# Filler matmuls on the tensor engine before the projection and transposed-score waits of selected late front-phase steps

A Trainium2 kernel in raw Bass, reviewed for correctness before it was run.

## The reference

~~~python
import numpy as np
import jax
import jax.numpy as jnp
def _softmax(x, axis=-1):
    return jax.nn.softmax(x, axis=axis)
def _gelu(x):
    return jax.nn.gelu(x, approximate=True)
def _silu(x):
    return jax.nn.silu(x)
def _sigmoid(x):
    return jax.nn.sigmoid(x)
def _layernorm(x, axis=-1, eps=1e-05):
    m = jnp.mean(x, axis=axis, keepdims=True)
    v = jnp.var(x, axis=axis, keepdims=True)
    return (x - m) / jnp.sqrt(v + eps)
def _scatter_add(tgt, idx, src, axis=0):
    return tgt.at[idx].add(src)
def _segment_sum(src, seg, n):
    return jax.ops.segment_sum(src, seg, n)
kernel_name = 'mk_early_fusion_d1_tok_img1024_r4_339a4b'
def setup_inputs(seed: int=0):
    np.random.seed(seed)
    _w = jnp.asarray
    def _rec_inputs():
        import jax
        import jax.numpy as jnp
        _rk = jax.random.key(seed)
        x = -0.00016672 + 0.999947 * jax.random.normal(jax.random.fold_in(_rk, 1), (64, 3, 96, 96), jnp.float32)
        txt = 0.00140885 + 1.4139 * jax.random.normal(jax.random.fold_in(_rk, 2), (64, 32, 256), jnp.float32)
        return (x, txt)
    x, txt = _rec_inputs()
    def _L0_tok_setup():
        import jax, jax.numpy as jnp
        import numpy as np
        B, C, H, W = (64, 3, 96, 96)
        P = 16
        NP = H // P * (W // P)
        PD = C * P * P
        ED = 256
        NCLS = 1
        def _layernorm(x, g, b, eps=1e-05):
            mu = jnp.mean(x, axis=-1, keepdims=True)
            var = jnp.mean(jnp.square(x - mu), axis=-1, keepdims=True)
            return (x - mu) * jax.lax.rsqrt(var + eps) * g + b
        key = jax.random.key(seed)
        ks = jax.random.split(key, 8)
        x = jax.random.normal(ks[0], (B, C, H, W), dtype=jnp.float32)
        ln1_g = jnp.ones((PD,), jnp.float32)
        ln1_b = jnp.zeros((PD,), jnp.float32)
        W_proj = jax.random.normal(ks[1], (PD, ED), jnp.float32) / np.sqrt(PD)
        b_proj = jnp.zeros((ED,), jnp.float32)
        ln2_g = jnp.ones((ED,), jnp.float32)
        ln2_b = jnp.zeros((ED,), jnp.float32)
        cls_token = jax.random.normal(ks[2], (1, NCLS, ED), jnp.float32)
        pos_emb = jax.random.normal(ks[3], (1, NP + NCLS, ED), jnp.float32)
        return {'x': x, 'ln1_g': ln1_g, 'ln1_b': ln1_b, 'W_proj': W_proj, 'b_proj': b_proj, 'ln2_g': ln2_g, 'ln2_b': ln2_b, 'cls_token': cls_token, 'pos_emb': pos_emb}
    _L0_tok_all = _L0_tok_setup()
    _L0_tok_in = {k: v for k, v in _L0_tok_all.items() if k in ('ln1_g', 'ln1_b', 'W_proj', 'b_proj', 'ln2_g', 'ln2_b', 'cls_token', 'pos_emb')}
    del _L0_tok_all
    def _L0_attn_setup():
        import jax, jax.numpy as jnp
        import numpy as np
        HIDDEN = 256
        N_HEAD = 16
        HEAD_DIM = HIDDEN // N_HEAD
        BATCH = 1
        SEQ = 1024
        THETA = 10000.0
        def _rope_cos_sin(seq_len, head_dim, dtype=jnp.float32):
            inv_freq = 1.0 / THETA ** (jnp.arange(0, head_dim, 2, dtype=dtype) / head_dim)
            t = jnp.arange(seq_len, dtype=dtype)
            freqs = jnp.outer(t, inv_freq)
            return (jnp.cos(freqs), jnp.sin(freqs))
        def _apply_rope(x, cos, sin):
            x2 = x.reshape(*x.shape[:-1], -1, 2)
            x_re, x_im = (x2[..., 0], x2[..., 1])
            c = cos[None, :, None, :]
            s = sin[None, :, None, :]
            out_re = x_re * c - x_im * s
            out_im = x_re * s + x_im * c
            out = jnp.stack([out_re, out_im], axis=-1)
            return out.reshape(x.shape)
        key = jax.random.key(seed)
        kx, kq, kk, kv = jax.random.split(key, 4)
        scale = 1.0 / np.sqrt(HIDDEN)
        return {'x': jax.random.normal(kx, (BATCH, SEQ, HIDDEN), dtype=jnp.float32), 'wq': jax.random.normal(kq, (HIDDEN, HIDDEN), dtype=jnp.float32) * scale, 'wk': jax.random.normal(kk, (HIDDEN, HIDDEN), dtype=jnp.float32) * scale, 'wv': jax.random.normal(kv, (HIDDEN, HIDDEN), dtype=jnp.float32) * scale}
    _L0_attn_all = _L0_attn_setup()
    _L0_attn_in = {k: v for k, v in _L0_attn_all.items() if k in ('wq', 'wk', 'wv')}
    del _L0_attn_all
    def _L0_ffn_setup():
        import jax, jax.numpy as jnp
        import numpy as np
        NUM_EXPERTS = 8
        TOP_K = 2
        MOE_DIM = 512
        def _moe_forward(x, moe_router, moe_w13, moe_w2):
            b, s, d = x.shape
            x_flat = x.reshape(b * s, d)
            router_logits = jnp.einsum('td,de->te', x_flat, moe_router)
            topk_logits, topk_idx = jax.lax.top_k(router_logits, TOP_K)
            topk_weights = jax.nn.softmax(topk_logits, axis=-1).astype(x.dtype)
            tokens = x_flat.shape[0]
            expert_ids = topk_idx.reshape(tokens * TOP_K)
            dispatch_weights = topk_weights.reshape(tokens * TOP_K)
            sort_idx = jnp.argsort(expert_ids, axis=0)
            token_ids = jnp.arange(tokens * TOP_K, dtype=jnp.int32) // TOP_K
            token_ids_sort = token_ids[sort_idx]
            x_sort = x_flat[token_ids_sort]
            w_sort = dispatch_weights[sort_idx].astype(x_flat.dtype)
            group_sizes = jnp.bincount(expert_ids, length=NUM_EXPERTS).astype(jnp.int32)
            w13_out = jax.lax.ragged_dot(x_sort, moe_w13, group_sizes)
            gate, up = jnp.split(w13_out, [MOE_DIM], axis=-1)
            hidden = jax.nn.silu(gate) * up
            out_dispatch = jax.lax.ragged_dot(hidden, moe_w2, group_sizes)
            out_flat = jnp.zeros_like(x_flat).at[token_ids_sort].add(out_dispatch * w_sort[:, None], mode='drop')
            return out_flat.reshape(b, s, d)
        key = jax.random.key(seed)
        k1, k2, k3, k4 = jax.random.split(key, 4)
        B, S, D = (4, 512, 256)
        x = jax.random.normal(k1, (B, S, D), dtype=jnp.float32)
        moe_router = jax.random.normal(k2, (D, NUM_EXPERTS), dtype=jnp.float32) * 0.02
        moe_w13 = jax.random.normal(k3, (NUM_EXPERTS, D, 2 * MOE_DIM), dtype=jnp.float32) * 0.02
        moe_w2 = jax.random.normal(k4, (NUM_EXPERTS, MOE_DIM, D), dtype=jnp.float32) * 0.02
        return {'x': x, 'moe_router': moe_router, 'moe_w13': moe_w13, 'moe_w2': moe_w2}
    _L0_ffn_all = _L0_ffn_setup()
    _L0_ffn_in = {k: v for k, v in _L0_ffn_all.items() if k in ('moe_router', 'moe_w13', 'moe_w2')}
    del _L0_ffn_all
    return {'x': x, 'txt': txt, 'L0_tok_ln1_g': _L0_tok_in['ln1_g'], 'L0_tok_ln1_b': _L0_tok_in['ln1_b'], 'L0_tok_W_proj': _L0_tok_in['W_proj'], 'L0_tok_b_proj': _L0_tok_in['b_proj'], 'L0_tok_ln2_g': _L0_tok_in['ln2_g'], 'L0_tok_ln2_b': _L0_tok_in['ln2_b'], 'L0_tok_cls_token': _L0_tok_in['cls_token'], 'L0_tok_pos_emb': _L0_tok_in['pos_emb'], 'L0_attn_wq': _L0_attn_in['wq'], 'L0_attn_wk': _L0_attn_in['wk'], 'L0_attn_wv': _L0_attn_in['wv'], 'L0_ffn_moe_router': _L0_ffn_in['moe_router'], 'L0_ffn_moe_w13': _L0_ffn_in['moe_w13'], 'L0_ffn_moe_w2': _L0_ffn_in['moe_w2']}
def reference(x, txt, L0_tok_ln1_g, L0_tok_ln1_b, L0_tok_W_proj, L0_tok_b_proj, L0_tok_ln2_g, L0_tok_ln2_b, L0_tok_cls_token, L0_tok_pos_emb, L0_attn_wq, L0_attn_wk, L0_attn_wv, L0_ffn_moe_router, L0_ffn_moe_w13, L0_ffn_moe_w2):
    import jax
    import jax.numpy as jnp
    def _L0_tok_ref(x, ln1_g, ln1_b, W_proj, b_proj, ln2_g, ln2_b, cls_token, pos_emb):
        import jax, jax.numpy as jnp
        import numpy as np
        B, C, H, W = (64, 3, 96, 96)
        P = 16
        NP = H // P * (W // P)
        PD = C * P * P
        ED = 256
        NCLS = 1
        def _layernorm(x, g, b, eps=1e-05):
            mu = jnp.mean(x, axis=-1, keepdims=True)
            var = jnp.mean(jnp.square(x - mu), axis=-1, keepdims=True)
            return (x - mu) * jax.lax.rsqrt(var + eps) * g + b
        b = x.shape[0]
        h, w = (H // P, W // P)
        patches = x.reshape(b, C, h, P, w, P)
        patches = patches.transpose(0, 2, 4, 3, 5, 1).reshape(b, h * w, P * P * C)
        z = _layernorm(patches, ln1_g, ln1_b)
        z = jnp.einsum('bnp,pe->bne', z, W_proj) + b_proj
        z = _layernorm(z, ln2_g, ln2_b)
        cls = jnp.broadcast_to(cls_token, (b, NCLS, ED))
        z = jnp.concatenate([cls, z], axis=1)
        z = z + pos_emb
        return z
    def _L0_attn_ref(x, wq, wk, wv):
        import jax, jax.numpy as jnp
        import numpy as np
        HIDDEN = 256
        N_HEAD = 16
        HEAD_DIM = HIDDEN // N_HEAD
        BATCH = 1
        SEQ = 1024
        THETA = 10000.0
        def _rope_cos_sin(seq_len, head_dim, dtype=jnp.float32):
            inv_freq = 1.0 / THETA ** (jnp.arange(0, head_dim, 2, dtype=dtype) / head_dim)
            t = jnp.arange(seq_len, dtype=dtype)
            freqs = jnp.outer(t, inv_freq)
            return (jnp.cos(freqs), jnp.sin(freqs))
        def _apply_rope(x, cos, sin):
            x2 = x.reshape(*x.shape[:-1], -1, 2)
            x_re, x_im = (x2[..., 0], x2[..., 1])
            c = cos[None, :, None, :]
            s = sin[None, :, None, :]
            out_re = x_re * c - x_im * s
            out_im = x_re * s + x_im * c
            out = jnp.stack([out_re, out_im], axis=-1)
            return out.reshape(x.shape)
        B, S, _ = x.shape
        xq = (x @ wq.T).reshape(B, S, N_HEAD, HEAD_DIM).astype(jnp.float32)
        xk = (x @ wk.T).reshape(B, S, N_HEAD, HEAD_DIM).astype(jnp.float32)
        xv = (x @ wv.T).reshape(B, S, N_HEAD, HEAD_DIM).astype(jnp.float32)
        cos, sin = _rope_cos_sin(S, HEAD_DIM)
        q = _apply_rope(xq, cos, sin)
        k = _apply_rope(xk, cos, sin)
        scores = jnp.einsum('bqhd,bkhd->bhqk', q, k) / jnp.sqrt(jnp.asarray(HEAD_DIM, dtype=q.dtype))
        attn = jax.nn.softmax(scores, axis=-1)
        out = jnp.einsum('bhqk,bkhd->bqhd', attn, xv)
        return out.reshape(B, S, N_HEAD * HEAD_DIM)
    def _L0_ffn_ref(x, moe_router, moe_w13, moe_w2):
        import jax, jax.numpy as jnp
        import numpy as np
        NUM_EXPERTS = 8
        TOP_K = 2
        MOE_DIM = 512
        def _moe_forward(x, moe_router, moe_w13, moe_w2):
            b, s, d = x.shape
            x_flat = x.reshape(b * s, d)
            router_logits = jnp.einsum('td,de->te', x_flat, moe_router)
            topk_logits, topk_idx = jax.lax.top_k(router_logits, TOP_K)
            topk_weights = jax.nn.softmax(topk_logits, axis=-1).astype(x.dtype)
            tokens = x_flat.shape[0]
            expert_ids = topk_idx.reshape(tokens * TOP_K)
            dispatch_weights = topk_weights.reshape(tokens * TOP_K)
            sort_idx = jnp.argsort(expert_ids, axis=0)
            token_ids = jnp.arange(tokens * TOP_K, dtype=jnp.int32) // TOP_K
            token_ids_sort = token_ids[sort_idx]
            x_sort = x_flat[token_ids_sort]
            w_sort = dispatch_weights[sort_idx].astype(x_flat.dtype)
            group_sizes = jnp.bincount(expert_ids, length=NUM_EXPERTS).astype(jnp.int32)
            w13_out = jax.lax.ragged_dot(x_sort, moe_w13, group_sizes)
            gate, up = jnp.split(w13_out, [MOE_DIM], axis=-1)
            hidden = jax.nn.silu(gate) * up
            out_dispatch = jax.lax.ragged_dot(hidden, moe_w2, group_sizes)
            out_flat = jnp.zeros_like(x_flat).at[token_ids_sort].add(out_dispatch * w_sort[:, None], mode='drop')
            return out_flat.reshape(b, s, d)
        return _moe_forward(x, moe_router, moe_w13, moe_w2)
    h = _L0_tok_ref(x, L0_tok_ln1_g, L0_tok_ln1_b, L0_tok_W_proj, L0_tok_b_proj, L0_tok_ln2_g, L0_tok_ln2_b, L0_tok_cls_token, L0_tok_pos_emb)
    h = jnp.concatenate([h, txt], axis=1)
    h = h + _L0_attn_ref(_layernorm(h, axis=-1), L0_attn_wq, L0_attn_wk, L0_attn_wv)
    h = h + _L0_ffn_ref(_layernorm(h, axis=-1), L0_ffn_moe_router, L0_ffn_moe_w13, L0_ffn_moe_w2)
    return h
_drawn_inputs = setup_inputs
def setup_inputs(seed=0):
    import zlib
    import numpy as np
    out = dict(_drawn_inputs(seed))
    spreads = {'L0_tok_ln1_g': (1.0, 0.2),
     'L0_tok_ln1_b': (0.0, 0.1),
     'L0_tok_b_proj': (0.0, 0.1),
     'L0_tok_ln2_g': (1.0, 0.2),
     'L0_tok_ln2_b': (0.0, 0.1)}
    factors = {'L0_ffn_moe_router': 5.618, 'L0_ffn_moe_w13': 4.814, 'L0_ffn_moe_w2': 4.801}
    for name, (base, spread) in spreads.items():
        noise = np.random.default_rng([zlib.crc32(name.encode()), seed]).standard_normal(out[name].shape)
        drawn = base * np.exp(spread * noise) if base else spread * noise
        out[name] = jnp.asarray(drawn.astype(out[name].dtype))
    for name, factor in factors.items():
        out[name] = (out[name] * factor).astype(out[name].dtype)
    return out
~~~

## The kernel before

This version passed the check below.

Parts that the change does not touch are left out, as marked.

~~~python
from contextlib import ExitStack
import math
import numpy as np
import concourse.bass as bass
from concourse import mybir
BATCH, CHANNELS, IMAGE, PATCH = 64, 3, 96, 16
GRID = IMAGE // PATCH
PATCHES = GRID * GRID
DIM, TEXT = 256, 32
SEQ = 1 + PATCHES + TEXT
TOKENS = BATCH * SEQ
PATCH_DIM = CHANNELS * PATCH * PATCH
HEADS, HEAD_DIM = 16, 16
EXPERTS, HIDDEN, TOP_K = 8, 512, 2
EPS = 1e-5
P = 128
NT = BATCH * PATCHES // P
KT = PATCH_DIM // P
KD = DIM // P
KH = HIDDEN // P
PAD = 32
CH = HEADS * PAD // P
TILES_MOE = (TOKENS * TOP_K + EXPERTS * (P - 1)) // P
SPARES = 4
SPARE = SPARES * P
BANK = 512
W_EXPERT = KD * 2 * HIDDEN + KH * DIM
G = -(-TOKENS // P)
RING = 6 * SEQ
O_RING = 3 * P
V_RING, VB_RING = 3, 5
W_CHUNK = 512
CHUNKS = EXPERTS * W_EXPERT // W_CHUNK
PART = 1024
PARTS = EXPERTS * W_EXPERT // PART
PART_BUFS = 3
POS = 160
TXT_PARTS = [0, 12, 36, 64]
TXT_STEP = [None, 1, 9]
LAST_STEP = BATCH + 9
AHEAD = 20
MERGE = BATCH + 2
DEPTH = 4
GROUP = 5
RUN = 15
RUNS = -(-G // RUN)
assert RUN * P <= 2 ** 11 and AHEAD % GROUP == 0 and G % GROUP == 0 and RUN % GROUP == 0
PLACED = 2 * G // GROUP
PLACED_AHEAD = 2 * AHEAD // GROUP
TILES_AHEAD = (AHEAD * P * TOP_K - EXPERTS * (P - 1)) // P + 1
TILES_LATER = TILES_MOE - TILES_AHEAD
RUNS_AHEAD = -(-AHEAD // RUN)
COUNT_AT = 400
OUTSIDE = 1000.0 * P
CHUNK_FROM = 17
WARM = 12
SPARE_STEP = 2
PART_FROM = 3
EARLY = [-10, -9, -8, -7, -6, -5]
EARLIEST = len(EARLY)
def build(nc, patches, txt, ln1_g, ln1_b, w_proj, b_proj, ln2_g, ln2_b, cls_token, pos_emb,
          cls_place,
          wqkv, router, experts_w, ident, rope, prefix, out):
    fp32, i32, fp16, bf16 = mybir.dt.float32, mybir.dt.int32, mybir.dt.float16, mybir.dt.bfloat16
    ALU, ACT, AX = mybir.AluOpType, mybir.ActivationFunctionType, mybir.AxisListType
    ctx = ExitStack()
    with ctx:
        def sb(name, shape, dt=fp32):
            return ctx.enter_context(nc.sbuf_tensor(name, shape, dt))
        def sem(name):
            return ctx.enter_context(nc.semaphore(name))
        pos_rows = nc.dram_tensor("pos_rows", (POS, DIM), fp32).ap()
        h_rows = nc.dram_tensor("h_rows", (TOKENS, DIM), fp32).ap()
        xn_rows = nc.dram_tensor("xn_rows", (TOKENS + SPARE, DIM + EXPERTS), fp32).ap()
        bank = [ctx.enter_context(nc.psum_tensor(f"bank{i}", [P, BANK], fp32)) for i in range(4, 8)]
        quad = ctx.enter_context(nc.psum_tensor("quad", [P, 4, BANK], fp32))
        b4, b5, b6, b7 = bank
        idt = sb("idt", [P, P])
        eps_pow = sb("eps_pow", [P, 1])
        wqkv_hi, wqkv_lo = (sb(f"wqkv_{x}", [P, KD, 3 * DIM], fp16) for x in ("hi", "lo"))
        w_hi, w_lo = (sb(f"w_{x}", [P, EXPERTS * W_EXPERT], fp16) for x in ("hi", "lo"))
        scale = sb("scale", [P, 2])
        unscale = sb("unscale", [P, 2])
        up_scale, y_scale = sb("up_scale", [P, 1]), sb("y_scale", [P, 1])
        router_sb = sb("router_sb", [P, KD, EXPERTS])
        prefix_sb = sb("prefix_sb", [P, P])
        ones = sb("ones", [P, P])
# ... lines 88 to 97 left out
        def front():
            with ExitStack() as st:
                def tb(name, shape, dt=fp32):
                    return st.enter_context(nc.sbuf_tensor(name, shape, dt))
# ... lines 102 to 131 left out
                st4, mv4, ve4, rs4 = tb("st4", [P, 6]), ring("mv4", [P, 2]), tb("ve4", [P, 1]), ring("rs4", [P, 1])
                x_hi, x_lo = ring("fx_hi", [P, KD, P], fp16), ring("fx_lo", [P, KD, P], fp16)
                rot, qk = tb("rot", [P, 2, 2 * HEADS, HEAD_DIM]), tb("qk", [P, 2 * HEADS, HEAD_DIM])
                qT, kE, kO = (tb(n, [P, 2, RING]) for n in ("qT", "kE", "kO"))
# ... lines 136 to 140 left out
                denom = tb("denom", [P, HEADS])
                xn2T = tb("xn2T", [P, KD, P])
                w_raw = ring("w_raw", [P, W_CHUNK], n=3)
                names = """wg_more sel_more ones_set pow_set consts_in bias_in gain_in qkv_in rope_in router_in pos_in pos_added cls_in cls_added
# ... lines 145 to 190 left out
                LATER = G - AHEAD
                PHASE = [(0, AHEAD), (AHEAD, G)]
# ... lines 193 to 231 left out
                REV, FIRST_CHOICE, SECOND_CHOICE, GAPS, GATES, COUNT, RANK, NUMBERS, SLOTS = 40, 45, 48, 49, 50, 51, 52, 53, 54
                LANES = {55: range(0, 2), 56: range(2, 4), 58: range(4, 6), 60: range(6, 8)}
                IN_TILES = {59: range(0, 2), 60: range(2, 4), 61: range(4, 8)}
                NUMBERED = {60: range(0, 2), 61: range(2, 4), 62: range(4, 8)}
                TABLE, BEHIND = 62, 63
                U_CHOICE, U_SECOND, U_COUNT, U_GATES, U_BASES, U_SPREAD, U_SLOTS = 8, 9, 10, 11, 12, 13, 14
                U_LANES = {15 + k: range(8 + k, 9 + k) for k in range(6)}
                U_IN_TILES = {15 + k: range(2 * k, 2 * k + 2) for k in range(7)}
                U_NUMBERED = {16 + k: range(2 * k, 2 * k + 2) for k in range(7)}
                U_PLACED = {18 + k: range(2 * k, 2 * k + 2) for k in range(7)}
                U_PASSED, U_EXPERTS, U_FOUND, U_BEHIND = 22, 23, 25, 26
# ... lines 243 to 256 left out
                ZM = {k: n for n, k in enumerate(mm_step)}
                START = mm_step[0] - 2
                assert mm_step[EARLIEST] > 2 and all(mm_step[n] <= first[need[n]] - 9 for n in range(NT))
                XL = {mm_step[n] - (2 if n < EARLIEST else 5): n for n in range(2, NT)}
# ... lines 261 to 264 left out
                SCALE_STEP = START + PART_FROM + PARTS
                PEAK_STEP = SCALE_STEP + 1
                QKV_STEP = START + 3
# ... lines 268 to 281 left out
                for b in range(BATCH):
                    oT_saved.append(oT_saved[-1] + len(pieces(SEQ * b, SEQ, O_RING)))
                    vb_count[b] = vb_count.get(b - VB_RING, 0) + 1 + (tile_of(SEQ * b) != tile_of(SEQ * b + SEQ - 1))
                def segments(n):
                    at = P * n
# ... lines 287 to 292 left out
                for n in range(NT):
                    z_count[n] = z_count.get(n - 2, 0) + len(list(segments(n)))
                def upper(ap):
                    return ap[:, :, :].bitcast(bf16)
                ORDER = [(c, j) for c in range(2) for j in range(2)]
# ... lines 298 to 302 left out
                def logits_at(t):
                    return b5[:, KD * P:KD * P + EXPERTS] if t < MERGE else b4[:, 0:EXPERTS]
                def turned_bank(t):
                    return b5 if t < MERGE else b4
# ... lines 307 to 315 left out
                N = TILES_MOE
# ... lines 317 to 377 left out
                def experts_act(act):
                    def step(t):
# ... lines 380 to 388 left out
                        if on:
# ... lines 390 to 392 left out
                            if has(-2):
                                act.wait_ge(d["hid_ready"], n - 1)
                            nc.scalar.activation(silu[q], quad[:, 2 * q, :], ACT.Silu, scale=unscale[:, 1:2]).then_inc(d["silu_ready"], 1)
                        n, q, half, on, has = part(t)
                        if on:
# ... lines 398 to 404 left out
                def experts_dve(dve):
                    def step(t):
# ... lines 407 to 414 left out
                        if on:
# ... lines 416 to 419 left out
                            if has(-2):
                                dve.wait_ge(d["hid_hi_ready"], n - 1)
                                dve.wait_ge(d["hid_lo_ready"], n - 1)
                            nc.vector.scalar_tensor_tensor(out=hid[q], in0=quad[:, 2 * q + 1, :], scalar=up_scale[:, :], in1=silu[q],
                                                           op0=ALU.mult, op1=ALU.mult).then_inc(d["hid_ready"], 1)
                        n, q, half, on, has = part(t)
# ... lines 426 to 451 left out
                def experts_pe(pe):
                    def terms(dst, hi, lo, chunks, col, width):
                        for k in range(chunks):
                            for m, (x, w) in enumerate(((hi, w_hi), (hi, w_lo), (lo, w_hi))):
                                last = nc.tensor.matmul(dst, x[:, k, :], w[:, bass.ds(col + k * (2 * width if width == HIDDEN else width), width)],
                                                        start=(k == 0 and m == 0), stop=(k == chunks - 1 and m == 2))
                        return last
# ... lines 459 to 465 left out
                    def up(t):
                        n, q, half, on, has = part(t)
                        if on:
# ... lines 469 to 474 left out
                            if has(-2):
                                pe.wait_ge(d["hid_ready"], n - 1)
                            terms(quad[:, 2 * q, :], x_hi[q], x_lo[q], KD, expert[n] * W_EXPERT, HIDDEN).then_inc(d["gate_mm"], 1)
                            terms(quad[:, 2 * q + 1, :], x_hi[q], x_lo[q], KD, expert[n] * W_EXPERT + HIDDEN,
                                  HIDDEN).then_inc(d["up_mm"], 1)
# ... lines 480 to 507 left out
                with nc.Block() as block:
# ... lines 509 to 790 left out
                    def _(dve):
# ... lines 792 to 967 left out
                        def step(t):
                            if 0 <= t < BATCH:
# ... lines 970 to 975 left out
                                nc.vector.tensor_reduce(nm_src[b % 2][:, :].rearrange("p (g j) -> p g j", g=4)[:, :, 0:4],
                                                        quad[0:SEQ, :, 0:4 * SEQ].rearrange("p g (j k) -> p g j k", k=SEQ),
                                                        AX.X, ALU.max, negate=True).then_inc(s["max_ready"], 1)
                            if t == PEAK_STEP:
                                peak_of(1, quad[:, 3, 4 * SEQ:4 * SEQ + P])
                            if t in BT:
                                g = BT[t]
# ... lines 983 to 990 left out
                                nc.vector.tensor_tensor(att[0:r, :].rearrange("p (n d) -> p n d", d=HEAD_DIM), o[:, :, 0:HEAD_DIM],
                                                        denom[0:r, :, None].broadcast_to([r, HEADS, HEAD_DIM]), ALU.mult).then_inc(s["att_ready"], 1)
                            for n in chunk_step.get(t - 1, ()):
                                dve.wait_ge(w_in[n % 3], 16 * (n // 3 + 1))
                                dve.wait_ge(s["w_hi_ready"], n + 1)
# ... lines 996 to 1004 left out
                            if t in XT:
# ... lines 1006 to 1010 left out
                                if g >= 2:
                                    dve.wait_ge(s["v_mm"], g - 1)
                                nc.vector.tensor_tensor(x_lo[g % 2][:, :, 0:r], b5[:, 0:KD * P].rearrange("p (c n) -> p c n", c=KD)[:, :, 0:r],
                                                        x_hi[g % 2][:, :, 0:r], ALU.subtract).then_inc(s["x_lo_ready"], 1)
                            if t in PJ:
# ... lines 1016 to 1070 left out
                            if t == QKV_STEP - 1:
                                dve.wait_ge(s["qkv_in"], 16)
                                own_max(0, wqkv_sb, AX.XY, apply_absolute_value=True)
                            if t == QKV_STEP:
                                peak_of(0, b5[:, DIM:DIM + P])
# ... lines 1076 to 1078 left out
                            if t in part_step:
                                n = part_step[t]
                                dve.wait_ge(part_in[n % PART_BUFS], 16 * (n // PART_BUFS + 1))
                                nc.vector.tensor_reduce(largest[:, n:n + 1], w_part[n % PART_BUFS], AX.X, ALU.max,
                                                        apply_absolute_value=True).then_inc(s["part_max"], 1)
                            if t == SCALE_STEP:
                                dve.wait_ge(s["part_max"], PARTS)
# ... lines 1086 to 1105 left out
                            if t == SLOTS:
                                dve.wait_ge(s["consts"], 5 + RUNS)
                                slots(0)
                            for n in LANES.get(t, ()):
                                mark_lanes(n)
                            for n in IN_TILES.get(t, ()):
                                mark_tiles(n, in_tile_ahead[n], 0, 0, TILES_AHEAD)
                            if t == TABLE:
# ... lines 1114 to 1128 left out
                        def route(u):
# ... lines 1130 to 1142 left out
                            if u == U_SLOTS:
                                slots(1)
                            for n in U_LANES.get(u, ()):
                                mark_lanes(n)
                            for n in U_IN_TILES.get(u, ()):
                                mark_tiles(n, in_tile_later[n], 1, TILES_AHEAD, TILES_MOE)
                            if u == U_PASSED:
# ... lines 1150 to 1158 left out
                    def _(act):
# ... lines 1160 to 1174 left out
                        def qkv_high():
                            act.wait_ge(s["qkv_scaled"], 1)
                            nc.scalar.activation(wqkv_hi[:, :, :], wqkv_sb, ACT.Copy, scale=scale[:, 0:1]).then_inc(s["qkv_hi"], 1)
                            act.wait_ge(s["rope_in"], 16)
                            nc.scalar.activation(rope_sb[:, :, :, :], rope_sb[:, :, :, :], ACT.Copy, scale=unscale[:, 0:1]).then_inc(s["rope_scaled"], 1)
# ... lines 1180 to 1195 left out
                        def step(t):
                            if t in XT:
# ... lines 1198 to 1202 left out
                                if g >= 2:
                                    act.wait_ge(s["v_mm"], g - 1)
                                evac(x_hi[g % 2][:, :, 0:r], chunks(b5[:, 0:KD * P], KD)[:, :, 0:r], s["x_hi_ready"])
                            if t in LG:
                                g = LG[t]
                                r = rows[g]
                                act.wait_ge(s["xn2_turned"], g + 1)
                                if g >= 1:
                                    act.wait_ge(s["logits_mm"], g)
                                evac(xn2T[:, :, 0:r], chunks(turned_bank(t)[:, KD * P:2 * KD * P], KD)[:, :, 0:r], s["xn2T_ready"])
                            if t in QT:
                                g = QT[t]
# ... lines 1215 to 1243 left out
                            if 0 <= b < BATCH:
                                act.wait_ge(s["st_mm"], b + 1)
                                if b >= 2:
                                    act.wait_ge(s["o_mm"], b - 1)
                                nc.scalar.activation(probs[b % 2][0:SEQ, :, :], quad[0:SEQ, :, 0:4 * SEQ], ACT.Exp,
                                                     scale=HEAD_DIM ** -0.5).then_inc(s["probs_ready"], 1)
                            b = t - 3
# ... lines 1251 to 1281 left out
                            if t + 1 in ZM and ZM[t + 1] < EARLIEST:
                                n = ZM[t + 1]
                                act.wait_ge(s["xT0_turned"], n + 1)
                                if n >= 2:
                                    act.wait_ge(s["z_mm"], n - 1)
                                evac(xT[n % 2][:, 0:384], quad[:, 2 * (n % 2), 0:384], s["xT0_ready"])
                                act.wait_ge(s["xT1_turned"], n + 1)
                                evac(xT[n % 2][:, 384:768], quad[:, 2 * (n % 2) + 1, 0:384], s["xT1_ready"])
                            if t + 2 in ZM and ZM[t + 2] >= EARLIEST:
                                n = ZM[t + 2]
                                act.wait_ge(s["xT0_turned"], n + 1)
                                act.wait_ge(s["z_mm"], n - 1)
                                evac(xT[n % 2][:, 0:384], b4[:, 0:384], s["xT0_ready"])
                            if t + 1 in ZM and ZM[t + 1] >= EARLIEST:
                                n = ZM[t + 1]
                                act.wait_ge(s["xT1_turned"], n + 1)
                                evac(xT[n % 2][:, 384:768], b4[:, 0:384], s["xT1_ready"])
                            if t >= 0:
                                norm_patches(t)
                            if t == GAPS:
                                open_gates()
                            for n in chunk_step.get(t, ()):
                                act.wait_ge(w_in[n % 3], 16 * (n // 3 + 1))
                                if n == 0:
                                    act.wait_ge(s["scales_ready"], 1)
                                evac(w_hi[:, n * W_CHUNK:(n + 1) * W_CHUNK], w_raw[n % 3][:, :], s["w_hi_ready"], scale=scale[:, 1:2])
                        each(step)
                        experts_step = experts_act(act)
                        experts_step(-1)
                        def drain(u):
                            if MERGE + u < LAST_STEP:
                                step(MERGE + u)
                        def late_logits(u):
                            t = MERGE + u - 1
                            if t >= MERGE and t in LG:
                                save_logits(t)
                        merged(experts_step, drain, late_logits)
                    @block.tensor
                    def _(pe):
                        def turn(dst, src, r, signal):
                            for c in range(src.shape[1] // P):
                                to = nc.tensor.transpose(dst[:, c * P:c * P + r], src[:, c * P:(c + 1) * P], idt[0:r, 0:r])
                            to.then_inc(signal, 1)
                        def project(dst, g, cols):
                            r = rows[g]
                            for k in range(KD):
                                for m, (x, w) in enumerate(((x_hi, wqkv_hi), (x_hi, wqkv_lo), (x_lo, wqkv_hi))):
                                    to = nc.tensor.matmul(dst, x[g % 2][:, k, 0:r], w[:, k, cols], start=(k == 0 and m == 0), stop=(k == KD - 1 and m == 2))
                            return to
                        pe.wait_ge(s["ones_set"], 1)
                        for i in range(WARM):
                            nc.tensor.matmul(b6[:, 0:P], ones[:, :], ones[:, :], start=True, stop=True)
                        pe.wait_ge(s["consts_in"], 64)
                        pe.wait_ge(s["ones_set"], 2)
                        for k in range(KT):
                            pe.wait_ge(s[("wg_ready", "wg_more")[k % 2]], k // 2 + 1)
                            to = nc.tensor.matmul(b4[:, 0:DIM], mean_ones[:, :], wg[:, k, :], start=(k == 0), stop=(k == KT - 1))
                        to.then_inc(s["col_mm"], 1)
                        pe.wait_ge(s["wide_ready"], KT)
                        for k in range(KT):
                            to = nc.tensor.matmul(b5[:, 0:DIM], b1_wide[:, k, :], wp[:, k, :], start=(k == 0), stop=(k == KT - 1))
                        to.then_inc(s["bias_mm"], 1)
                        def spread_peaks(dst):
                            nc.tensor.matmul(dst, ones[:, :], peaks, start=True, stop=True).then_inc(s["peak_mm"], 1)
                        def add_places(a):
                            hi = PHASE[a][1]
                            pe.wait_ge(s["chosen"], a + 1)
                            if a == 0:
                                pe.wait_ge(s["z_ready"], NT)
                                pe.wait_ge(s["rot_ready"], upto(PJ, RANK))
                            else:
                                pe.wait_ge(s["logits_saved"], G)
                            ranks = b4[:, 0:G * EXPERTS].rearrange("p (b g e) -> p b g e", g=GROUP, e=EXPERTS)
                            groups = hi // GROUP
                            nc.tensor.matmul(b4[:, 0:hi * EXPERTS], prefix_h, both[:, 0:hi, :].rearrange("p g e -> p (g e)"),
                                             start=True, stop=False, skip_group_check=True)
                            for b in range(groups - 1):
                                at = (b + 1) * GROUP
                                nc.tensor.matmul(b4[:, at * EXPERTS:hi * EXPERTS].rearrange("p (g e) -> p g e", e=EXPERTS), ones_h,
                                                 in_group[:, b, None, :].broadcast_to([P, hi - at, EXPERTS]), start=False, stop=False, skip_group_check=True)
                            for m in range(GROUP - 1):
                                nc.tensor.matmul(ranks[:, 0:groups, m + 1:, :], ones_h,
                                                 both_groups[:, 0:groups, m, None, :].broadcast_to([P, groups, GROUP - 1 - m, EXPERTS]),
                                                 start=False, stop=(m == GROUP - 2), skip_group_check=True)
                            for b in range(groups):
                                to = nc.tensor.matmul(b4[:, COUNT_AT:COUNT_AT + EXPERTS], ones_h, in_group[:, b, :], start=(b == 0), stop=(b == groups - 1),
                                                      skip_group_check=True)
                            to.then_inc(s["place_mm"], 1)
                        def place(n, of, width, groups, done):
# ... lines 1371 to 1374 left out
                            for g in range(GROUP):
                                to = nc.tensor.matmul(b4[:, run * width:(run + 1) * width], at_lane[n][:, g, :], of[:, g, :],
                                                      start=(b.start == run * RUN and j == 0 and g == 0),
                                                      stop=((b.stop == groups * GROUP or b.stop % RUN == 0) and j == 1 and g == GROUP - 1))
                            to.then_inc(s["placed"], 1)
                        def back_turn(t):
                            if t in BT:
# ... lines 1382 to 1387 left out
                                for cc in range(CH):
                                    to = nc.tensor.transpose(b7[0:r, cc * P:(cc + 1) * P], oT[:, cc, at:at + r], idt[:, :])
                                to.then_inc(s["o_turned"], 1)
                        def banks_read(t):
# ... lines 1392 to 1397 left out
                        def turn_normed(t):
                            if t in LG:
                                g = LG[t]
                                pe.wait_ge(s["xn2_ready"], g + 1)
                                turn(turned_bank(t)[:, KD * P:2 * KD * P], xn2[g % 2][0:rows[g], :], rows[g], s["xn2_turned"])
                        def logits_of(t):
                            if t in LG:
                                g = LG[t]
                                r = rows[g]
                                if g == 0:
                                    pe.wait_ge(s["router_in"], 32)
                                for k in range(KD):
                                    to = nc.tensor.matmul(logits_at(t)[0:r, :], xn2T[:, k, 0:r], router_sb[:, k, :], start=(k == 0), stop=(k == KD - 1))
                                to.then_inc(s["logits_mm"], 1)
                        def weigh_values(t):
                            b = t - 3
                            if 0 <= b < BATCH:
# ... lines 1415 to 1422 left out
                                for cc in range(CH):
                                    for x in range(4):
                                        n = 4 * cc + x
                                        c, g, odd = n // 8, n % 8 // 2, n % 2
                                        j = 2 * c + odd
                                        to = nc.tensor.matmul(b7[PAD * x:PAD * (x + 1), cc * SEQ:(cc + 1) * SEQ], vb[b % VB_RING][0:SEQ, n, :],
                                                              probs[b % 2][0:SEQ, g, j * SEQ:(j + 1) * SEQ], start=True, stop=True)
                                to.then_inc(s["o_mm"], 1)
                        def turn_tokens(t):
# ... lines 1432 to 1439 left out
                        def step(t):
                            b = t
                            if 0 <= b < BATCH:
# ... lines 1443 to 1447 left out
                                    pe.wait_ge(s["probs_ready"], b - 2)
                                pe.wait_ge(s["qk_saved"], saved[tile_of(SEQ * b + SEQ - 1) + 1])
                                if t == PEAK_STEP:
                                    pe.wait_ge(s["own_max"], 2)
                                    spread_peaks(quad[:, 3, 4 * SEQ:4 * SEQ + P])
                                at = SEQ * b % RING
                                high = slice(2 * at + 1, 2 * (at + SEQ), 2)
                                for j, (c, odd) in enumerate(ORDER):
                                    for g in range(4):
                                        band = slice(PAD * g, PAD * (g + 1))
                                        to = nc.tensor.matmul(quad[0:SEQ, g, j * SEQ:(j + 1) * SEQ], upper(qT)[band, c, high],
                                                              upper((kE, kO)[odd])[band, c, high], start=True, stop=True)
                                to.then_inc(s["s_mm"], 1)
                            back_turn(t)
                            if t == QKV_STEP:
                                pe.wait_ge(s["own_max"], 1)
                                pe.wait_ge(s["bias_ready"], 1)
                                spread_peaks(b5[:, DIM:DIM + P])
                            if t in LG and t not in XT:
                                banks_read(t)
                            if t >= 0:
                                turn_tokens(t)
                            turn_normed(t)
                            if t in QT:
                                g = QT[t]
                                r = rows[g]
                                pe.wait_ge(s["q_added"], g + 1)
                                pe.wait_ge(s["k_added"], g + 1)
                                pe.wait_ge(s["qk_saved"], saved[g])
                                if batches(t - 2):
                                    pe.wait_ge(s["nm_saved"], batches(t - 2))
                                if g == 0:
                                    pe.wait_ge(s["z_ready"], upto(ZM, t - 1))
                                turn(b6, qk[0:r, :, :].rearrange("p n d -> p (n d)"), r, s["qk_turned"])
                            if t in PJ:
                                g = PJ[t]
                                r = rows[g]
                                if g == 0:
                                    pe.wait_ge(s["qkv_lo"], 1)
                                pe.wait_ge(s["x_hi_ready"], g + 1)
                                pe.wait_ge(s["x_lo_ready"], g + 1)
                                if g >= 1:
                                    pe.wait_ge(s["rot_ready"], g)
                                if t > RANK:
                                    pe.wait_ge(s["rank_ready"], 1)
                                if upto(ZM, t) > EARLIEST:
                                    pe.wait_ge(s["z_ready"], upto(ZM, t))
                                if upto(ZM, t + 1) > EARLIEST:
                                    pe.wait_ge(s["xT0_ready"], upto(ZM, t + 1))
                                project(b4[0:r, :], g, slice(0, 2 * DIM)).then_inc(s["qk_mm"], 1)
                            if t < 0:
                                turn_tokens(t)
                            if t in ZM and ZM[t] >= EARLIEST:
                                n = ZM[t]
                                pe.wait_ge(s["xT0_ready"], n + 1)
                                pe.wait_ge(s["xT1_ready"], n + 1)
                                for k in range(KT // 2):
                                    nc.tensor.matmul(b4[:, 0:DIM], xT[n % 2][:, k * P:(k + 1) * P], wc[:, k, :], start=(k == 0), stop=False)
                            if t == RANK:
                                add_places(0)
                            b = t - 2
                            if 0 <= b < BATCH:
                                pe.wait_ge(s["max_ready"], batches(t))
                                pe.wait_ge(s["nm_saved"], b + 1)
                                if b >= 1:
                                    pe.wait_ge(s["probs_ready"], b)
                                if b == 0:
                                    pe.wait_ge(s["sel_set"], 1)
                                if t == PEAK_STEP:
                                    pe.wait_ge(s["peak_ready"], 2)
                                at = SEQ * b % RING
                                for j, (c, odd) in enumerate(ORDER):
                                    for g in range(4):
                                        band = slice(PAD * g, PAD * (g + 1))
                                        nc.tensor.matmul(quad[0:SEQ, g, j * SEQ:(j + 1) * SEQ], (kE, kO)[odd][band, c, at:at + SEQ],
                                                         qT[band, c, at:at + SEQ], start=True, stop=False)
                                    for g in range(4):
                                        band = slice(PAD * g, PAD * (g + 1))
                                        to = nc.tensor.matmul(quad[0:SEQ, g, j * SEQ:(j + 1) * SEQ], sel[band, j, :], nm[b % 2][band, :],
                                                              start=False, stop=True)
                                to.then_inc(s["st_mm"], 1)
                            if t in ZM and ZM[t] >= EARLIEST:
                                n = ZM[t]
                                for k in range(KT // 2, KT):
                                    to = nc.tensor.matmul(b4[:, 0:DIM], xT[n % 2][:, k * P:(k + 1) * P], wc[:, k, :], start=False, stop=(k == KT - 1))
                                to.then_inc(s["z_mm"], 1)
                            weigh_values(t)
                            b = t - 1
                            if 0 <= b < BATCH:
                                pe.wait_ge(s["max_ready"], b + 1)
                                pe.wait_ge(s["qk_saved"], saved[upto(QT, t)])
                                if b >= 1:
                                    pe.wait_ge(s["nm_saved"], b)
                                nc.tensor.transpose(b6[:, 0:SEQ], nm_src[b % 2][:, :], idt[0:SEQ, 0:SEQ]).then_inc(s["nm_turned"], 1)
                            if t in PJ or t in LG:
                                if upto(XT, t):
                                    pe.wait_ge(s["x_lo_ready"], upto(XT, t))
                                if upto(PJ, t - 1):
                                    pe.wait_ge(s["v_ready"], upto(PJ, t - 1))
                                if upto(LG, t - 1):
                                    pe.wait_ge(s["logits_saved"], upto(LG, t - 1))
                                if upto(LG, t):
# ... lines 1550 to 1554 left out
                            if t + 1 in ZM and ZM[t + 1] < EARLIEST:
                                n = ZM[t + 1]
                                pe.wait_ge(x_in[n % 2], 16 * (n // 2 + 1))
                                if n >= 2:
                                    pe.wait_ge(s["xT1_ready"], n - 1)
                                turn(quad[:, 2 * (n % 2), :], xt[n % 2][:, 0:384], P, s["xT0_turned"])
                                turn(quad[:, 2 * (n % 2) + 1, :], xt[n % 2][:, 384:768], P, s["xT1_turned"])
                            if t in ZM and ZM[t] < EARLIEST:
                                n = ZM[t]
# ... lines 1564 to 1569 left out
                                for k in range(KT):
                                    to = nc.tensor.matmul(z_bank(n)[:, 0:DIM], xT[n % 2][:, k * P:(k + 1) * P], wc[:, k, :], start=(k == 0), stop=(k == KT - 1))
                                to.then_inc(s["z_mm"], 1)
                            if t == TABLE:
# ... lines 1574 to 1605 left out
                        def route(u):
                            if u == U_GATES:
                                add_places(1)
                            for n in U_PLACED.get(u, ()):
                                if n == 0:
                                    pe.wait_ge(s["rank_ready"], 2)
# ... lines 1612 to 1614 left out
def kernel(**inputs):
# ... lines 1616 to 1618 left out
    N, PT = GRID, PATCH
# ... lines 1620 to 1628 left out
    pos = a["L0_tok_pos_emb"].reshape(1 + PATCHES, DIM)
    w13 = a["L0_ffn_moe_w13"].reshape(EXPERTS, KD, P, 2 * HIDDEN).transpose(2, 0, 1, 3).reshape(P, EXPERTS, -1)
    w2 = a["L0_ffn_moe_w2"].reshape(EXPERTS, KH, P, DIM).transpose(2, 0, 1, 3).reshape(P, EXPERTS, -1)
    experts_w = np.concatenate([w13, w2], axis=2).reshape(P, -1)
    arrays = dict(
# ... lines 1634 to 1636 left out
        cls_token=a["L0_tok_cls_token"].reshape(1, DIM), pos_emb=np.tile(pos[1:], (5, 1))[:POS], cls_place=pos[:1],
# ... lines 1638 to 1643 left out
    for name, x in arrays.items():
        x = np.ascontiguousarray(x)
        sent[f"in_{name}"] = x
        args[name] = nc.dram_tensor(f"in_{name}", x.shape, mybir.dt.from_np(x.dtype), kind="ExternalInput").ap()
    out = nc.dram_tensor("out", (TOKENS + SPARE, DIM), mybir.dt.float32, kind="ExternalOutput").ap()
# ... lines 1649 to 1652 left out
~~~

## The change

The change keeps the tensor engine busy in the late steps of the front phase, where it would otherwise idle while other engines finish, so that its clock stays at the full rate. A helper `fill(n)` issues n dummy 128-column fp16 matmuls on the already loaded `wqkv_hi` weights. They write to columns 384 to 511 of the first `quad` bank, which the score matrices leave unused. Two tables give the number of fillers per step, ahead of the projection wait and ahead of the transposed-score wait.

~~~diff
--- before.py
+++ after.py
@@ -39,8 +39,10 @@
 TXT_STEP = [None, 1, 9]
 LAST_STEP = BATCH + 9
 AHEAD = 20
 MERGE = BATCH + 2
+FILL_PROJECT = {53: 22}
+FILL_SCORES = {51: 8, 52: 8, 59: 12, 60: 10, 61: 18, 62: 18, 63: 16, 64: 16}
 DEPTH = 4
 GROUP = 5
 RUN = 15
 RUNS = -(-G // RUN)
@@ -1327,8 +1329,11 @@
                             for k in range(KD):
                                 for m, (x, w) in enumerate(((x_hi, wqkv_hi), (x_hi, wqkv_lo), (x_lo, wqkv_hi))):
                                     to = nc.tensor.matmul(dst, x[g % 2][:, k, 0:r], w[:, k, cols], start=(k == 0 and m == 0), stop=(k == KD - 1 and m == 2))
                             return to
+                        def fill(n):
+                            for i in range(n):
+                                nc.tensor.matmul(quad[:, 0, 384:512], wqkv_hi[:, i % KD, 0:P], wqkv_hi[:, i % KD, P:2 * P], start=True, stop=True)
                         pe.wait_ge(s["ones_set"], 1)
                         for i in range(WARM):
                             nc.tensor.matmul(b6[:, 0:P], ones[:, :], ones[:, :], start=True, stop=True)
                         pe.wait_ge(s["consts_in"], 64)
@@ -1483,8 +1488,9 @@
                                 g = PJ[t]
                                 r = rows[g]
                                 if g == 0:
                                     pe.wait_ge(s["qkv_lo"], 1)
+                                fill(FILL_PROJECT.get(t, 0))
                                 pe.wait_ge(s["x_hi_ready"], g + 1)
                                 pe.wait_ge(s["x_lo_ready"], g + 1)
                                 if g >= 1:
                                     pe.wait_ge(s["rot_ready"], g)
@@ -1506,8 +1512,9 @@
                             if t == RANK:
                                 add_places(0)
                             b = t - 2
                             if 0 <= b < BATCH:
+                                fill(FILL_SCORES.get(t, 0))
                                 pe.wait_ge(s["max_ready"], batches(t))
                                 pe.wait_ge(s["nm_saved"], b + 1)
                                 if b >= 1:
                                     pe.wait_ge(s["probs_ready"], b)
~~~

## The check

The check is the build for the chip, then a run in the instruction-level simulator with its race detector on. The run must end, and the outputs must be finite and agree with the reference within bounds. The ways it can end:

A. it passes
B. a data race: two accesses to the same memory (SBUF, PSUM or DRAM) that nothing orders, a PSUM bank conflict among them
C. a semaphore race: a wait that different increments can meet, or an increment or clear that is not ordered with a wait and can change what the wait sees
D. deadlock or hang: instructions wait on each other for ever, whether the build finds the cycle, the simulator stops, or the run times out
E. NaN or inf turns up in an output or on the way
F. wrong values: finite, but they differ from the reference by more than the check allows
G. a read of memory that was never written or still holds another tile's data, or an access out of bounds
H. the build refuses the kernel: no space, an operand or instruction that the hardware rules do not allow, or a check of the builder such as low-precision accumulation
I. the chip stops the program with an error

## The review, before the run

**Operands and shapes.** `wqkv_hi[:, i % KD, 0:P]` and `[..., P:2 * P]` are [128, 128] fp16 slices inside 3*DIM = 768 columns. The output is 128 fp32 columns inside one 512-column bank. `wqkv_hi` was scaled near `QKV_STEP` and used by earlier projections, so by step 51 it is written and nothing rewrites it in the code shown. Safe.

**Values.** SEQ = 1 + 36 + 32 = 69, so scores occupy columns 0 to 275 of each `quad` bank. The fillers write 384 to 511, so no score byte is touched. `PEAK_STEP` uses bank 3, columns 276 to 403. The expert phase later writes whole banks with its own `start=True`. Safe.

**Accumulation bits.** Each filler is `start=True, stop=True` and clears bits across bank 0. The S matmuls are complete in themselves. The transposed-score groups open only after the `FILL_SCORES` call and close before any later fill. The b4 accumulation that is open within steps in `ZM` is in another bank. Safe.

**Semaphores.** `fill` neither increments nor waits, so all counts stay as before. No deadlock or semaphore race follows.

**Bank ownership of quad[0].** This is the place that deserves the least trust. At step t the PE writes S for batch t and signals `s_mm`. DVE then reads `quad[0:SEQ, :, 0:4 * SEQ]` in `tensor_reduce` and increments `max_ready`. That read covers bank 0, partitions 0 to 68, so quadrants 0 to 2. The fillers write bank 0 on all 128 partitions.

`fill(FILL_SCORES.get(t, 0))` stands immediately before `pe.wait_ge(s["max_ready"], batches(t))`, the wait that would order the PE behind this read. At t = 61, for example, 18 fillers issue after the PE has signalled S of batch 61, with nothing shown that waits for max of batch 61. In a step whose projection waits for an `x_lo_ready` produced in the same step, DVE order would cover the maximum. That cannot cover every listed step.

At t = 53, `fill(22)` precedes even the `x_hi_ready` and `x_lo_ready` waits. The earlier waits shown in that step (`qk_saved` and `probs_ready` for `b - 2` among them) concern older work and do not imply `max_ready` of 54.

At t = 64 there is no S batch, so the guard `probs_ready >= b - 2` is skipped. ACT may still be in `Exp` of batch 61, whose transposed scores were written in step 63. The wait `probs_ready >= 62` comes only after the ten-... sixteen fillers of that step. This is a second unordered pair, PE write against ACT read of bank 0.

Disjoint columns do not help. The Trainium skill's PSUM page says that two engines on the same bank and 32-partition quadrant collide even at disjoint columns, and that the hardware does not arbitrate. The idle time being filled is largely the time in which DVE reads the scores, so the overlap is real as well as unordered.

**How the old code treated this.** It waits by bank, not by column. At `PEAK_STEP` it waits for `peak_ready` before writing columns 0 to 275, although the peak is at 276 and above. At `QKV_STEP` it waits for `bias_ready` on b5 columns 0 to 255 before writing 256 to 383. The fillers break that discipline for `quad[0]`.

**Other engines and buffers.** The fillers write no SBUF or DRAM, and their PE-to-PE overwrites are in order. No NaN can arise in data that is consumed.

The way it could pass is that omitted lines order the maxima and the exponentials ahead of every filler, or that the detector compares bytes only. The existing bank-level waits argue against the second.

Chances: A 14%, B 80%, C 1%, D 1%, E 1%, F 1%, G 1%, H 1%, I 0%.

Forecast: B

## The result

The version failed with a data race.

~~~text
PsumBankConflict: PSUM bank conflict (core 0): DVE READ(quad) and the earlier PE WRITE(quad) both use PSUM bank 4, partitions 0-31, and nothing orders them: the earlier instruction is PE instruction #4192 and engine DVE is only synchronized with PE instructions through #4176. Two engines may not access one 2048-byte PSUM bank within the same 32-partition quadrant at the same time, reads included and whether or not their bytes overlap (here partitions 0-127 on PE and 0-68 on DVE): the bank is one single-ported RAM per partition and the hardware does not arbitrate. On trn2 the NEFF runs to completion and NRT reports TRAINIUM_NC_ERROR_TYPE_PSUM_COLLISION (NRT_EXEC_COMPLETED_WITH_ERR, code 1004), a colliding read can return corrupted data and a colliding Activation or DVE write is mostly dropped; measured for every pairing of a PE write, an Activation read or write and a DVE read or write in one block, clean across quadrants and across banks. Order the two with a semaphore wait, or put them on different banks. (neuron-cc's scheduler fences such pairs, in a pass concourse does not run; Tile serializes the accesses to each PSUM bank.)
Prior Instruction I-15686 :  PE Matmult out=[dt.float32@quad_set+384:[[2048, 128], [1, 128]]] in=[dt.float16@wqkv_hi_set+896:[[1536, 128], [1, 128]], dt.float16@wqkv_hi_set+768:[[1536, 128], [1, 128]]] start_tensor_calc=True stop_tensor_calc=True tile_size=(128, 128) tile_position=(0, 0) 
Current Instruction I-5599 : DVE TensorReduce wait:S[f_nm_turned]>=50 out=[dt.float32@nm_src1_set:[[128, 69], [32, 4], [1, 4]]] in=[dt.float32@quad_set:[[2048, 69], [512, 4], [69, 4], [1, 69]]] op=AluOpType.max axis=AxisListType.X negate=True  update:S[f_max_ready]++1
~~~

## The repair

A later version passed the same check. Against the failing version:

~~~diff
--- before.py
+++ after.py
@@ -34,20 +34,20 @@
 PART = 1024
 PARTS = EXPERTS * W_EXPERT // PART
 PART_BUFS = 3
 POS = 160
 TXT_PARTS = [0, 12, 36, 64]
 TXT_STEP = [None, 1, 9]
 LAST_STEP = BATCH + 9
 AHEAD = 20
 MERGE = BATCH + 2
-FILL_PROJECT = {53: 22}
-FILL_SCORES = {51: 8, 52: 8, 59: 12, 60: 10, 61: 18, 62: 18, 63: 16, 64: 16}
+FILL_PROJECT = {53: 12}
+FILL_SCORES = {51: 4, 59: 6, 60: 6, 61: 9, 62: 9, 63: 8, 64: 8}
 DEPTH = 4
 GROUP = 5
 RUN = 15
 RUNS = -(-G // RUN)
 assert RUN * P <= 2 ** 11 and AHEAD % GROUP == 0 and G % GROUP == 0 and RUN % GROUP == 0
 PLACED = 2 * G // GROUP
 PLACED_AHEAD = 2 * AHEAD // GROUP
 TILES_AHEAD = (AHEAD * P * TOP_K - EXPERTS * (P - 1)) // P + 1
 TILES_LATER = TILES_MOE - TILES_AHEAD
@@ -1324,21 +1324,33 @@
                             for c in range(src.shape[1] // P):
                                 to = nc.tensor.transpose(dst[:, c * P:c * P + r], src[:, c * P:(c + 1) * P], idt[0:r, 0:r])
                             to.then_inc(signal, 1)
                         def project(dst, g, cols):
                             r = rows[g]
                             for k in range(KD):
                                 for m, (x, w) in enumerate(((x_hi, wqkv_hi), (x_hi, wqkv_lo), (x_lo, wqkv_hi))):
                                     to = nc.tensor.matmul(dst, x[g % 2][:, k, 0:r], w[:, k, cols], start=(k == 0 and m == 0), stop=(k == KD - 1 and m == 2))
                             return to
-                        def fill(n):
+                        def fill(t, n):
+                            if not n:
+                                return
+                            dst = b6
+                            if t < 3:
+                                dst = b7
+                                pe.wait_ge(s["z_ready"], 5)
+                            elif t in QT:
+                                dst = b7
+                                assert t not in BT
+                                pe.wait_ge(s["oT_ready"], oT_saved[t - 3])
+                            else:
+                                pe.wait_ge(s["nm_saved"], t - 1)
                             for i in range(n):
-                                nc.tensor.matmul(quad[:, 0, 384:512], wqkv_hi[:, i % KD, 0:P], wqkv_hi[:, i % KD, P:2 * P], start=True, stop=True)
+                                nc.tensor.matmul(dst[:, 0:DIM], wqkv_hi[:, i % KD, 0:P], wqkv_hi[:, i % KD, P:P + DIM], start=True, stop=True)
                         pe.wait_ge(s["ones_set"], 1)
                         for i in range(WARM):
                             nc.tensor.matmul(b6[:, 0:P], ones[:, :], ones[:, :], start=True, stop=True)
                         pe.wait_ge(s["consts_in"], 64)
                         pe.wait_ge(s["ones_set"], 2)
                         for k in range(KT):
                             pe.wait_ge(s[("wg_ready", "wg_more")[k % 2]], k // 2 + 1)
                             to = nc.tensor.matmul(b4[:, 0:DIM], mean_ones[:, :], wg[:, k, :], start=(k == 0), stop=(k == KT - 1))
                         to.then_inc(s["col_mm"], 1)
@@ -1483,19 +1495,19 @@
                                     pe.wait_ge(s["nm_saved"], batches(t - 2))
                                 if g == 0:
                                     pe.wait_ge(s["z_ready"], upto(ZM, t - 1))
                                 turn(b6, qk[0:r, :, :].rearrange("p n d -> p (n d)"), r, s["qk_turned"])
                             if t in PJ:
                                 g = PJ[t]
                                 r = rows[g]
                                 if g == 0:
                                     pe.wait_ge(s["qkv_lo"], 1)
-                                fill(FILL_PROJECT.get(t, 0))
+                                fill(t, FILL_PROJECT.get(t, 0))
                                 pe.wait_ge(s["x_hi_ready"], g + 1)
                                 pe.wait_ge(s["x_lo_ready"], g + 1)
                                 if g >= 1:
                                     pe.wait_ge(s["rot_ready"], g)
                                 if t > RANK:
                                     pe.wait_ge(s["rank_ready"], 1)
                                 if upto(ZM, t) > EARLIEST:
                                     pe.wait_ge(s["z_ready"], upto(ZM, t))
                                 if upto(ZM, t + 1) > EARLIEST:
@@ -1507,21 +1519,21 @@
                                 n = ZM[t]
                                 pe.wait_ge(s["xT0_ready"], n + 1)
                                 pe.wait_ge(s["xT1_ready"], n + 1)
                                 for k in range(KT // 2):
                                     nc.tensor.matmul(b4[:, 0:DIM], xT[n % 2][:, k * P:(k + 1) * P], wc[:, k, :], start=(k == 0), stop=False)
                             if t == RANK:
                                 add_places(0)
                             b = t - 2
                             if 0 <= b < BATCH:
-                                fill(FILL_SCORES.get(t, 0))
+                                pe.wait_ge(s["nm_saved"], b + 1)
+                                fill(t, FILL_SCORES.get(t, 0))
                                 pe.wait_ge(s["max_ready"], batches(t))
-                                pe.wait_ge(s["nm_saved"], b + 1)
                                 if b >= 1:
                                     pe.wait_ge(s["probs_ready"], b)
                                 if b == 0:
                                     pe.wait_ge(s["sel_set"], 1)
                                 if t == PEAK_STEP:
                                     pe.wait_ge(s["peak_ready"], 2)
                                 at = SEQ * b % RING
                                 for j, (c, odd) in enumerate(ORDER):
                                     for g in range(4):
~~~

## Which parts matter

Each of these was run through the same check:

- only the part of the repair at lines 43 to 44 (from `FILL_PROJECT = {53: 22}`) of the failing version: failed with a data race, as before
- the repair without its part at lines 43 to 44 (from `FILL_PROJECT = {53: 22}`) of the failing version: was refused by the build ("AssertionError:  /   line 1610, in _: each(step) /   line 304, in each: step(t)")

## Why

The fault is where `fill` writes and where it is called. Each filler writes `quad[:, 0, 384:512]`, columns 384 to 511 of the first bank of `quad`, on all 128 partitions. The message calls this PSUM bank 4. That fits the order of allocation: `b4` to `b7`, the tensors named `bank4` to `bank7`, are allocated before `quad` and would take physical banks 0 to 3. It is not `b4`.

The DVE instruction named is the `tensor_reduce` over `quad[0:SEQ, :, 0:4 * SEQ]`. It reads columns 0 to 275 of that bank on partitions 0 to 68. No column is shared, but the bank and the quadrant are.

The step can be counted. The reduce writes `nm_src1`, so its batch is odd. It waits for `nm_turned` to reach 50. `nm_src[b % 2]` can be rewritten for batch b once batch b-2 has been turned, which is b-1 turns, so b = 51. The wait line itself is left out, but the parity agrees. Step 51 is also the first key in either table.

In step 51 the PE order is:
- The 16 score matmuls of batch 51, ending in `s_mm`.
- The middle of the step.
- `fill(FILL_SCORES.get(t, 0))`, 8 fillers.
- `pe.wait_ge(s["max_ready"], batches(t))`.

The wait that puts the PE behind the DVE read comes after the fillers. On the other side, the DVE is synchronised only with PE instructions through #4176, and the named filler is #4192. The 50th turn belongs to batch 49, which is turned in step 50, so it does not cover the fillers either. The filler's operand offsets, 768 and 896, mean `i % KD` is 1.

**The repair.** The part that cures the race moves the destination to `b6` or `b7` and waits for the last reader of that bank:
- In a step outside `QT`, by the lines shown, the last content of `b6` is the turned maxima of batch t-2, written in step t-1. `nm_saved >= t - 1` says they have been read. The turned q and k were read before that, by the `qk_saved` wait ahead of that transpose.
- In a `QT` step, `b6` holds q and k turned in the same step, so `b7` is used, after `oT_ready`. `back_turn` also writes `b7`, hence `assert t not in BT`.

Judging by the semaphores (some of the reading lines are left out), readers after the fillers wait for PE signals that come later in PE order. So this looks like a cure and not something that merely silences the check: the engines are on different banks or are ordered.

The tables alone (smaller counts, key 52 dropped) failed with the race as before. The rest without them was refused with an AssertionError inside `step`. The only assert the repair adds there is `assert t not in BT`, and 52 is the only key dropped. So step 52 is most likely in both `QT` and `BT`. The table part is therefore needed to build the repaired `fill`, but it does not remove the race. The smaller counts go with fillers twice as wide (`DIM` columns instead of `P`); eight of 128 and four of 256 stream the same number.

Moving `nm_saved >= b + 1` ahead of `fill` repeats the wait inside `fill` on the `b6` path, since b + 1 = t - 1. With the old destination it would say nothing of batch t's maximum (not run). The `t < 3` branch is never reached with the keys given.

A smaller repair that keeps `quad` would put the `FILL_SCORES` call after the `max_ready` and `probs_ready` waits (not run). That would also move the fillers out of the wait they were meant to fill. `FILL_PROJECT` would need its own wait.

Not settled: which filler #4192 is among those with odd `i`, whether the other listed steps also conflict, and whether the ACT `Exp` read of `quad` near step 64 would be reported. The output printed shows one conflict.

## On a chip

It can do harm on a chip when the filler and the reduce overlap in time. The Trainium skill's PSUM page says two engines on one bank and 32-partition quadrant collide even at disjoint columns, the run ends with status 1004, and the colliding read mostly returns wrong data. The tool message agrees on the collision and the status, and says a colliding read can return corrupted data; no chip run of this kernel is shown.

## The review in hindsight

The review forecast B and named the pair the tool reported: a filler into `quad[0]` against the DVE `tensor_reduce`. The deciding step was to place the call against the wait: "stands immediately before `pe.wait_ge(s["max_ready"], batches(t))`, the wait that would order the PE behind this read". It then refused to accept the disjoint columns as a defence, using the rule by bank and quadrant, and supported that with the old code's waits at `PEAK_STEP` and `QKV_STEP`.

It worked steps 61, 53 and 64 but not step 51, the first key, where the reported conflict arose. The same argument applies there unchanged.

One sentence went beyond the code: "The idle time being filled is largely the time in which DVE reads the scores, so the overlap is real as well as unordered." No timing is shown. The missing order was enough for the checker. The ACT `Exp` pair at step 64 is plausible from the lines printed, but no run shows it.

## What to carry to other kernels

When dummy matmuls or other filler work are added, treat their destination as a real PSUM write. List every engine that reads or writes that bank in the same 32-partition quadrants, even at other columns, and find the wait that orders each one. Check that this wait comes before the new instruction in the engine's program: work placed in front of a wait to use idle time does not get the order that wait gives. For any other destination, check that the bank's last reader has been waited for, that no accumulation group is open in it, that the columns written hold nothing still to be read, and that its next users on other engines wait for a signal that comes after the filler. Fewer fillers into the wrong bank did not help here.
